# A change to a kernel

A Trainium2 kernel in Tile for eight cores. Each change is traced through the code before it is run; then its result is given, and at the end why.

## The inputs

From the reference program:

~~~python
kernel_name = 'mk_metaformer_d1_conv_nchw256_42d1e8'
~~~

The reference program's inputs, by name, type and shape, before any split over the cores:

~~~text
x: bfloat16 [4, 256, 64, 64]
L0_conv_wq: bfloat16 [64, 256]
L0_conv_bq: bfloat16 [64]
L0_conv_wk: bfloat16 [64, 256]
L0_conv_bk: bfloat16 [64]
L0_conv_wv: bfloat16 [256, 256]
L0_conv_bv: bfloat16 [256]
L0_ffn_attention_mask: bfloat16 [8, 1, 1, 4096]
L0_ffn_wr: bfloat16 [256, 1]
L0_ffn_br: bfloat16 [1]
L0_ffn_w1: bfloat16 [256, 1024]
L0_ffn_b1: bfloat16 [1024]
L0_ffn_w2: bfloat16 [1024, 256]
L0_ffn_b2: bfloat16 [256]
~~~

## The kernel

This version passes the check below. Lines that stand in the diff are not repeated here, as marked.

~~~python
from contextlib import ExitStack
import concourse.bass as bass
from concourse import mybir
from concourse.masks import make_identity
from concourse.libnrt import PhysicalAddress, get_dma_mask_from_physical, logical_to_physical_core_id
F32 = mybir.dt.float32
BF = mybir.dt.bfloat16
ALU = mybir.AluOpType
# ... lines 9 to 15 stand in the diff
ACT = mybir.EngineType.Activation
POOL = mybir.EngineType.Pool
SP = mybir.EngineType.SP
def route(arm, rank):
    phys = logical_to_physical_core_id(arm.logical - arm.logical % 8 + rank, arm.node_id_4)
    pa = PhysicalAddress.from_phys(phys, node_id=arm.node_id_4)
    return dict(pid=pa.pnc, routing_id=pa.rid, dma_engine_mask=get_dma_mask_from_physical(int(arm) % 128, phys))
def arrivals(arm, senders):
    me = int(arm) % 128
    base = arm.logical - arm.logical % 8
    total = 0
    for r in senders:
        src = logical_to_physical_core_id(base + r, arm.node_id_4)
        total += bin(get_dma_mask_from_physical(src, me)).count("1")
    return total
def input_shard_spec():
    return {"x": (("core_a", "core_b"), None, None, None)}
def kernel(tc, ins, outs):
    nc = tc.nc
    with tc.manual_schedule(engines={PE, DVE, ACT, POOL}):
        _kernel(tc, nc, ins, outs)
def _kernel(tc, nc, ins, outs):
    x, out = ins["x"], outs[0]
    wq, bq = ins["L0_conv_wq"], ins["L0_conv_bq"]
    wk = ins["L0_conv_wk"]
    wv, bv = ins["L0_conv_wv"], ins["L0_conv_bv"]
    wr, br = ins["L0_ffn_wr"], ins["L0_ffn_br"]
    w1, b1 = ins["L0_ffn_w1"], ins["L0_ffn_b1"]
    w2, b2 = ins["L0_ffn_w2"], ins["L0_ffn_b2"]
    pid_s = nc.sync.partition_id()
    pid_v = nc.vector.partition_id()
    half = pid_s % 2
    batch_v = pid_v // 2
    with ExitStack() as es:
        cp = es.enter_context(tc.sbuf_pool(name="const", bufs=1))
        wp = es.enter_context(tc.sbuf_pool(name="work", bufs=2))
        att = tc.sbuf_pool(name="att", bufs=1)
        at = att.__enter__()
        pre = tc.sbuf_pool(name="pre", bufs=1)
        pp = pre.__enter__()
        wvs = pp.tile([128, 2, 256], BF, name="wvs")
        nc.scalar.dma_start(out=wvs[:], in_=wv[:, :].rearrange("(t p) c -> p t c", p=128))
        wqk = pp.tile([128, 256], BF, name="wqk")
        nc.scalar.dma_start(out=wqk[0:64, :], in_=wk[:, :])
        nc.scalar.dma_start(out=wqk[64:128, :], in_=wq[:, :])
        xs = pp.tile([128, 2, 2048], BF, name="xs")
        for g in range(4):
            nc.sync.dma_start(
                out=xs[:, :, g * 512 : (g + 1) * 512].rearrange("p h (a b) -> p h a b", b=64),
                in_=x[0].rearrange("(h p) a b -> p h a b", p=128)[:, :, bass.ds(half * 32 + g * 8, 8), :],
            )
        bqd = cp.tile([128, 1], BF, name="bqd")
        nc.sync.dma_start(out=bqd[0:64, :], in_=bq[:].unsqueeze(1))
        nc.sync.dma_start(out=bqd[64:128, :], in_=bq[:].unsqueeze(1))
        bvb = cp.tile([128, 256], BF, name="bvb")
        nc.sync.dma_start(out=bvb[:], in_=bv[:].partition_broadcast(128))
        wrb = cp.tile([128, 256], BF, name="wrb")
        nc.sync.dma_start(out=wrb[:], in_=wr[:, 0].partition_broadcast(128))
        brb = cp.tile([128, 1], BF, name="brb")
        nc.sync.dma_start(out=brb[:], in_=br[:].partition_broadcast(128))
        w1s = cp.tile([128, 2, 1024], BF, name="w1s")
        nc.sync.dma_start(out=w1s[:], in_=w1[:, :].rearrange("(t p) h -> p t h", p=128))
        w2s = cp.tile([128, 8, 256], BF, name="w2s")
        nc.sync.dma_start(out=w2s[:], in_=w2[:, :].rearrange("(t p) d -> p t d", p=128))
        b1s = cp.tile([128, 8], BF, name="b1s")
        nc.sync.dma_start(out=b1s[:], in_=b1[:].rearrange("(t p) -> p t", p=128), allow_slow_non_contiguous=True)
        b2s = cp.tile([128, 2], BF, name="b2s")
        nc.sync.dma_start(out=b2s[:], in_=b2[:].rearrange("(t p) -> p t", p=128), allow_slow_non_contiguous=True)
        warm = cp.tile([128, 512], BF, name="warm")
        nc.vector.memset(warm[:], 0.0)
        warm2 = cp.tile([128, 1], BF, name="warm2")
        nc.scalar.activation(out=warm2[:], in_=warm[:, 0:1], func=ACTF.Exp)
        ident = cp.tile([128, 128], BF, name="ident")
        make_identity(nc, ident[:])
        ones = cp.tile([128, 128], BF, name="ones")
        nc.gpsimd.memset(ones[:], 1.0)
        nhalf = cp.tile([128, 8], F32, name="nhalf")
        nc.gpsimd.memset(nhalf[:], -0.5)
        kvo = [at.tile([128, KVW], BF, name=f"kvo{g}") for g in range(4)]
        kvr = [at.tile([128, KVW], BF, name=f"kvr{g}") for g in range(4)]
        for g in range(4):
            nc.gpsimd.memset(kvo[g][:, 0:1032].rearrange("p (a b) -> p a b", b=258)[:, :, 256:258], 1.0)
        def v_of(mt):
            t = (kvo if mt < 16 else kvr)[(mt % 16) // 4]
            return t[:, (mt % 4) * 258 : (mt % 4) * 258 + 257]
        def k_of(pair):
            t = (kvo if pair < 8 else kvr)[(pair % 8) // 2]
            return t[:, 1032 + (pair % 2) * 128 : 1032 + (pair % 2) * 128 + 128]
        qT = cp.tile([128, 2048], BF, name="qT")
        xT = at.tile([128, 16, 256], F32, name="xT")
        uT = cp.tile([128, 2, 2048], BF, name="uT")
        baseT = cp.tile([128, 2, 2048], BF, name="baseT")
        uu = cp.tile([128, 16, 256], BF, name="uu")
        bb = cp.tile([128, 16, 256], BF, name="bb")
        wmine = cp.tile([128, 16], F32, name="wmine")
        yT = cp.tile([128, 2, 2048], BF, name="yT")
        bank = es.enter_context(ExitStack())
        low = bank.enter_context(tc.psum_pool(name="ps_low", bufs=1, reuse_waits="tile"))
        upper = tc.psum_pool(name="ps_x", bufs=1, reuse_waits="tile")
        psx = upper.__enter__()
        turns = [0]
        def bank_tile(shape, dt, name, at=None):
            if at is None:
                at = turns[0] % 3
                turns[0] += 1
            return low.tile(shape, dt, name=name, tag=f"b{at}")
        for i in range(9):
            pw = bank_tile([128, 512], F32, "pw")
            nc.tensor.matmul(pw[:], lhsT=warm[:, 0:128], rhs=warm[:], start=True, stop=True)
        wb = cp.tile([128, 2, 384], BF, name="wb")
        x2 = pp.tile([128, 2, 2048], BF, name="x2")
        rstd = pp.tile([128, 16], F32, name="rstd")
        pst = bank_tile([128, 16, 2], F32, "pst", at=3)
        def square(g):
            sl = slice(g * 512, (g + 1) * 512)
            nc.vector.tensor_tensor(out=x2[:, 0, sl], in0=xs[:, 0, sl], in1=xs[:, 0, sl], op=ALU.mult)
            nc.scalar.activation(out=x2[:, 1, sl], in_=xs[:, 1, sl], func=ACTF.Square)
        def sums(g):
            for j in range(4 * g, 4 * g + 4):
                sj = slice(j * 128, (j + 1) * 128)
                for k, src in enumerate([xs, x2]):
                    for h in range(2):
                        nc.tensor.matmul(
# ... lines 139 to 156 stand in the diff
        for i, src in enumerate(wsrc):
            nc.vector.reduce_sum(rs[:, i : i + 1], src, axis=AX.X)
        nc.vector.tensor_scalar(out=rs[:], in0=rs[:], scalar1=1.0 / 256, scalar2=None, op0=ALU.mult)
        for i, src in enumerate(wsrc):
            nc.vector.tensor_scalar(
                out=wc[:, i, :], in0=src, scalar1=rs[:, i : i + 1], scalar2=256.0, op0=ALU.subtract, op1=ALU.mult
            )
        square(0)
        for h in range(2):
            pt = bank_tile([128, 384], BF, "pt")
            for i in range(3):
                nc.tensor.transpose(pt[:, i * 128 : (i + 1) * 128], wc[:, i, h * 128 : (h + 1) * 128], ident[:])
            nc.vector.tensor_copy(out=wb[:, h, :], in_=pt[:])
        def residual(g):
            px = bank_tile([128, 1024], BF, "px", at=g)
            for j in range(4):
                for h in range(2):
                    nc.tensor.transpose(
                        px[:, (j * 2 + h) * 128 : (j * 2 + h + 1) * 128],
                        xs[:, h, (g * 4 + j) * 128 : (g * 4 + j + 1) * 128], ident[:],
                    )
            nc.vector.tensor_tensor(
                out=xT[:, 4 * g : 4 * g + 4, :],
                in0=px[:].rearrange("p (a b) -> p a b", b=256),
                in1=bvb[:].unsqueeze(1).to_broadcast([128, 4, 256]),
                op=ALU.add,
            )
        def project(pr):
            ps = psx.tile([128, 2, 512], F32, name="psx", bufs=2)
            for j in range(2):
                sl = slice((pr * 2 + j) * 128, (pr * 2 + j + 1) * 128)
                for h in range(2):
                    nc.tensor.matmul(
                        ps[:, j, 0:384], lhsT=xs[:, h, sl], rhs=wb[:, h, :], start=(h == 0), stop=(h == 1)
                    )
            return pr, ps
        def evict(pr, ps):
            r2 = rstd[:, pr * 2 : pr * 2 + 2]
            kk = wp.tile([128, 2, 64], BF, name="kk", bufs=6)
            nc.vector.tensor_tensor(
                out=kk[:], in0=ps[:, :, 256:320], in1=r2.unsqueeze(2).to_broadcast([128, 2, 64]), op=ALU.mult
            )
            qq = wp.tile([128, 2, 2, 64], BF, name="qq", bufs=6)
            nc.vector.tensor_tensor(
                out=qq[:], in0=ps[:, :, 320:384].unsqueeze(2).to_broadcast([128, 2, 2, 64]),
                in1=r2.unsqueeze(2).unsqueeze(3).to_broadcast([128, 2, 2, 64]), op=ALU.mult,
            )
            for j in range(2):
                mt = pr * 2 + j
                nc.scalar.activation(
# ... lines 207 to 213 stand in the diff
                for j in range(2):
                    nc.tensor.transpose(
# ... lines 216 to 247 stand in the diff
                rank = arm.logical % 8
                for g in range(4):
                    cc.remote_dma(kvr[g][:], kvo[g][:], remote_sem=cc.sems[g], **route(arm, rank ^ 1))
                for g in range(4):
# ... lines 252 to 258 stand in the diff
            nc.vector.reduce_sum(wsum[:], wrb[:], axis=AX.X)
            nc.vector.tensor_scalar(out=wsum[:], in0=wsum[:], scalar1=1.0 / 256, scalar2=None, op0=ALU.mult)
            nc.vector.tensor_scalar(out=wrc[:], in0=wrb[:], scalar1=wsum[:], scalar2=None, op0=ALU.subtract)
            bnd = cp.tile([128, 1], F32, name="bnd")
            nc.vector.tensor_tensor_reduce(
                out=junk[:], in0=wrc[:], in1=wrc[:], scale=256.0, scalar=1e-30, op0=ALU.mult, op1=ALU.add,
# ... lines 265 to 286 stand in the diff
        def exchange():
            with tc.collective(replica_groups=GROUPS, shared_outs=[every[:]], sems=1) as cc:
                (recv,) = cc.sems
                n = cc.remote_dma_broadcast_einops(every[:], wmine[:], remote_sem=recv, repeat="R p f -> S p R f")
                cc.wait_inc(recv, n, acquire=[every[:]])
# ... lines 292 to 340 stand in the diff
        def scores(ch, b):
            s = pss.tile([128, 4, 512], F32, name="s")
            qs = slice(ch * 512, (ch + 1) * 512)
            for pr in range(2):
                for u in range(2):
                    nc.tensor.matmul(
                        s[:, pr * 2 + u, :], lhsT=k_of(b * 2 + pr)[u * 64 : u * 64 + 64, :],
                        rhs=qT[u * 64 : u * 64 + 64, qs], start=True, stop=True,
                    )
            pt = wp.tile([128, 4, 512], BF, name="pexp", bufs=3)
            for pr in range(2):
                nc.scalar.activation(
                    out=pt[:, pr * 2 : pr * 2 + 2, :], in_=s[:, pr * 2 : pr * 2 + 2, :], func=ACTF.Exp
                )
            return ch, b, pt
        def av(ch, b, pt):
            nonlocal acc
            if b == 0:
                acc = [bank_tile([128, 512], F32, f"acc{i}", at=i) for i in range(4)]
            order = [(j, nt) for j in range(4) for nt in range(4)]
            if b in (0, 7):
                order.sort(key=lambda o: o[1])
            for j, nt in order:
                mt = b * 4 + j
                nc.tensor.matmul(
                    acc[nt][:, 0:257], lhsT=pt[:, j, nt * 128 : (nt + 1) * 128], rhs=v_of(mt),
                    start=(mt == 0), stop=(mt == 31),
                )
        todo = [(ch, b) for ch in range(4) for b in range(8)]
        pend = scores(0, 0)
        for g in range(4):
            residual(g)
        later_constants()
        pre.__exit__(None, None, None)
        for nxt in todo[1:] + [None]:
            new = scores(*nxt) if nxt else None
            if nxt is None:
# ... lines 378 to 390 stand in the diff
            tc.psum_pool(name="ps_f", bufs=1, reuse_waits="tile") as psf,
        ):
            def flip(ch, src, dst, eng):
                cs = slice(ch * 512, (ch + 1) * 512)
                pu = psf.tile([128, 2, 512], BF, name="pu", bufs=2)
                for nt in range(4):
                    for h in range(2):
                        nc.tensor.transpose(
                            pu[:, h, nt * 128 : (nt + 1) * 128], src[:, ch * 4 + nt, h * 128 : (h + 1) * 128], ident[:]
                        )
                if eng is nc.scalar:
                    nc.scalar.copy(out=dst[:, :, cs], in_=pu[:])
                else:
                    nc.vector.tensor_copy(out=dst[:, :, cs], in_=pu[:])
            def ffn(ch):
                cs = slice(ch * 512, (ch + 1) * 512)
                hT = wp.tile([128, 8, 512], BF, name="hT")
                py = [psf.tile([128, 512], F32, name=f"py{dh}") for dh in range(2)]
                def back(ht):
                    for dh in range(2):
                        nc.tensor.matmul(
# ... lines 412 to 435 stand in the diff
                    )
                yield
            def threshold():
                wq = cp.tile([128, NROUND, 32], F32, name="wq")
                nc.vector.tensor_scalar(
                    out=wq[:, 0, :].rearrange("p (a b) -> p a b", b=16), in0=every[:, bass.ds(batch_v * 2, 2), :],
# ... lines 442 to 495 stand in the diff
                        return
# ... lines 497 to 556 stand in the diff
~~~

## The check

Each version is built for the chip and then run in the instruction-level simulator with its race detector on. The run must end, and the outputs must be finite and agree with the reference within bounds. A version can fail by a data race, a semaphore race, a deadlock, NaN or inf, wrong values, a read of memory that it has not written, or a refusal by the build. The simulator fills memory that was never written with NaN and refuses most reads of bytes that still belong to an earlier tile. Tile gives a tile its slot at its first write; tiles of one tag take their slots in the order in which the code first writes them, while other ready work may be reordered; a deadlock over slots is found when the kernel is built.

## Change 1, to the kernel above

~~~diff
--- before.py
+++ after.py
@@ -9,7 +9,9 @@
 ACTF = mybir.ActivationFunctionType
 AX = mybir.AxisListType
 GROUPS = [list(range(8))]
-NROUND = 6
+NROUND = 8
+NWAY = 8
+NT = NWAY - 1
 KVW = 4 * 258 + 2 * 128
 PE = mybir.EngineType.PE
 DVE = mybir.EngineType.DVE
@@ -139,18 +141,18 @@
                             pst[:, j, k : k + 1], lhsT=src[:, h, sj], rhs=ones[:, 0:1],
                             start=(j == 0 and k == 0 and h == 0), stop=(k == 1 and h == 1), skip_group_check=True,
                         )
-        def scales(g):
-            sl = slice(g * 4, g * 4 + 4)
-            t0 = wp.tile([128, 4], F32, name="t0")
+        def scales(a, b):
+            sl = slice(a, b)
+            t0 = wp.tile([128, b - a], F32, name=f"t0_{b - a}")
             nc.vector.tensor_copy(out=t0[:], in_=pst[:, sl, 0])
-            t1 = wp.tile([128, 4], F32, name="t1")
+            t1 = wp.tile([128, b - a], F32, name=f"t1_{b - a}")
             nc.vector.tensor_tensor(out=t1[:], in0=t0[:], in1=t0[:], op=ALU.mult)
-            t2 = wp.tile([128, 4], F32, name="t2")
+            t2 = wp.tile([128, b - a], F32, name=f"t2_{b - a}")
             nc.vector.scalar_tensor_tensor(
                 out=t2[:], in0=pst[:, sl, 1], scalar=256.0, in1=t1[:], op0=ALU.mult, op1=ALU.subtract
             )
             nc.vector.tensor_scalar(out=t2[:], in0=t2[:], scalar1=0.0, scalar2=65536e-6, op0=ALU.max, op1=ALU.add)
-            nc.gpsimd.tensor_tensor(out=rstd[:, sl], in0=t2[:], in1=nhalf[:, 0:4], op=ALU.pow)
+            nc.gpsimd.tensor_tensor(out=rstd[:, sl], in0=t2[:], in1=nhalf[:, 0 : b - a], op=ALU.pow)
         rs = cp.tile([128, 3], F32, name="rs")
         wc = pp.tile([128, 3, 256], BF, name="wc")
         wsrc = [wvs[:, 0, :], wvs[:, 1, :], wqk[:]]
@@ -207,7 +209,7 @@
                     out=v_of(mt)[:, 0:256], in_=ps[:, j, 0:256], func=ACTF.Copy, scale=rstd[:, mt : mt + 1]
                 )
             return kk, qq
-        def turn(g, kqs):
+        def turn(kqs):
             pk = bank_tile([128, 768], BF, "pk")
             for i, (kk, qq) in enumerate(kqs):
                 nc.tensor.transpose(pk[:, i * 128 : (i + 1) * 128], kk[:].rearrange("p a b -> p (a b)"), ident[:])
@@ -216,32 +218,39 @@
                         pk[:, 256 + (i * 2 + j) * 128 : 256 + (i * 2 + j + 1) * 128],
                         qq[:, j].rearrange("p a b -> p (a b)"), ident[:],
                     )
+            return pk
+        def unturn(g, pk):
             nc.vector.tensor_copy(out=kvo[g][:, 1032:1288], in_=pk[:, 0:256])
             nc.scalar.activation(
                 out=qT[:, g * 512 : (g + 1) * 512], in_=pk[:, 256:768], func=ACTF.Identity, bias=bqd[:], scale=1.0
             )
         sums(0)
-        scales(0)
+        scales(0, 4)
         pend = [project(0)]
         square(1)
         sums(1)
-        scales(1)
+        scales(4, 8)
+        square(2)
+        square(3)
+        sums(2)
+        sums(3)
+        kqs = []
         pend.append(project(1))
-        kqs = []
-        for p in range(2, 8):
+        kqs.append(evict(*pend.pop(0)))
+        scales(8, 16)
+        pend.append(project(2))
+        kqs.append(evict(*pend.pop(0)))
+        pks = []
+        for p in range(3, 8):
+            pend.append(project(p))
+            if p % 2:
+                pks.append(turn(kqs[p - 3 : p - 1]))
             kqs.append(evict(*pend.pop(0)))
-            if p < 4:
-                square(p)
-                sums(p)
-                scales(p)
-            pend.append(project(p))
-            if p >= 4 and p % 2 == 0:
-                turn(p // 2 - 2, kqs[:2])
-                kqs = kqs[2:]
-        for _ in range(2):
-            kqs.append(evict(*pend.pop(0)))
-        turn(2, kqs[:2])
-        turn(3, kqs[2:])
+            if p % 2 == 0:
+                unturn(p // 2 - 2, pks[p // 2 - 2])
+        kqs.append(evict(*pend.pop(0)))
+        unturn(2, pks[2])
+        unturn(3, turn(kqs[6:8]))
         upper.__exit__(None, None, None)
         with tc.collective(replica_groups=GROUPS, shared_outs=[t[:] for t in kvr], sems=4, stream="kv") as cc:
             for arm in tc.SwitchCoreId([POOL], n=128):
@@ -252,7 +261,7 @@
                     cc.wait_inc(cc.sems[g], arrivals(arm, [rank ^ 1]), acquire=[kvr[g][:]])
         def later_constants():
             nc.gpsimd.iota(
-                jj[:], pattern=[[1, 15]], base=1, channel_multiplier=0, allow_small_or_imprecise_dtypes=True
+                jj[:], pattern=[[1, NT]], base=1, channel_multiplier=0, allow_small_or_imprecise_dtypes=True
             )
             nc.vector.tensor_copy(out=brf[:], in_=brb[:])
             wsum = cp.tile([128, 1], F32, name="wsum")
@@ -265,22 +274,15 @@
                 accum_out=bnd[:],
             )
             nc.gpsimd.tensor_tensor(out=bnd[:], in0=bnd[:], in1=nhalf[:, 0:1], op=ALU.pow)
-            nc.vector.reciprocal(out=bnd[:], in_=bnd[:])
-            babs = cp.tile([128, 1], F32, name="babs")
-            nc.vector.tensor_scalar(out=babs[:], in0=brf[:], scalar1=-1.0, scalar2=None, op0=ALU.mult)
-            nc.vector.tensor_tensor(out=babs[:], in0=babs[:], in1=brf[:], op=ALU.max)
-            nc.vector.scalar_tensor_tensor(
-                out=bnd[:], in0=bnd[:], scalar=1.01, in1=babs[:], op0=ALU.mult, op1=ALU.add
-            )
-            nc.vector.reciprocal(out=binv[:], in_=bnd[:])
-            nc.vector.tensor_scalar(out=binv[:], in0=binv[:], scalar1=1.0 / 2.02, scalar2=None, op0=ALU.mult)
-            nc.vector.tensor_scalar(out=grid[:], in0=jj[:], scalar1=1.0 / 16, scalar2=None, op0=ALU.mult)
+            nc.vector.tensor_scalar(out=binv[:], in0=bnd[:], scalar1=1.0 / 2.02, scalar2=None, op0=ALU.mult)
+            nc.vector.tensor_scalar(out=grid[:], in0=jj[:], scalar1=1.0 / NWAY, scalar2=None, op0=ALU.mult)
             nc.vector.memset(lo0[:], 0.0)
-        jj = cp.tile([128, 15], F32, name="jj")
-        grid = cp.tile([128, 15], F32, name="grid")
+        jj = cp.tile([128, NT], F32, name="jj")
+        grid = cp.tile([128, NT], F32, name="grid")
         brf = cp.tile([128, 1], F32, name="brf")
         wrc = cp.tile([128, 256], F32, name="wrc")
         junk = cp.tile([128, 256], F32, name="junk")
+        junka = cp.tile([128, 256], BF, name="junka")
         binv = cp.tile([128, 1], F32, name="binv")
         lo0 = cp.tile([128, 1], F32, name="lo0")
         every = cp.tile([128, 8, 16], F32, name="every")
@@ -292,49 +294,59 @@
         def post(ch, acc):
             last = ch == 3
             lr = wp.tile([128, 4], F32, name="lr")
-            tt = at.tile([128, 4, 256], F32, name="tt", bufs=2)
-            mv = wp.tile([128, 4, 2], F32, name="mv")
+            tt = cp.tile([128, 4, 256], F32, name="tt", bufs=2)
+            mean = wp.tile([128, 4], F32, name="mean")
+            rsd = wp.tile([128, 4], F32, name="rsd")
             dot = wp.tile([128, 4], F32, name="dot")
-            pj = wp.tile([128, 4, 256], F32, name="pj", bufs=1)
+            s1 = wp.tile([128, 4], F32, name="s1")
+            s2 = wp.tile([128, 4], F32, name="s2")
             ve = wp.tile([128, 4], F32, name="ve")
             sl = slice(ch * 4, ch * 4 + 4)
-            def moments(nt):
-                bs = wp.tile([128, nc.vector.BN_STATS_DIM], F32, name="bs")
-                nc.vector.bn_stats(out=bs[:], in_=tt[:, nt, :])
-                nc.vector.bn_aggr(out=mv[:, nt, :], in_=bs[:])
-            def scale(a, b):
-                nc.vector.tensor_scalar(out=ve[:, a:b], in0=mv[:, a:b, 1], scalar1=1e-5, scalar2=None, op0=ALU.add)
-                nc.gpsimd.tensor_tensor(out=ve[:, a:b], in0=ve[:, a:b], in1=nhalf[:, a:b], op=ALU.pow)
             for nt in range(4):
-                nc.vector.reciprocal(out=lr[:, nt : nt + 1], in_=acc[nt][:, 256:257])
+                c = slice(nt, nt + 1)
+                nc.vector.reciprocal(out=lr[:, c], in_=acc[nt][:, 256:257])
                 nc.vector.scalar_tensor_tensor(
-                    out=tt[:, nt, :], in0=acc[nt][:, 0:256], scalar=lr[:, nt : nt + 1], in1=xT[:, ch * 4 + nt, :],
-                    op0=ALU.mult, op1=ALU.add,
+                    out=tt[:, nt, :], in0=acc[nt][:, 0:256], scalar=lr[:, c], in1=xT[:, ch * 4 + nt, :],
+                    op0=ALU.mult, op1=ALU.add, accum_out=s1[:, c],
                 )
+                nc.scalar.activation(out=junka[:], in_=tt[:, nt, :], func=ACTF.Square, accum_out=s2[:, c])
                 if last:
-                    nc.gpsimd.tensor_tensor(out=pj[:, nt, :], in0=tt[:, nt, :], in1=wrc[:], op=ALU.mult)
-                    moments(nt)
-                    if nt == 2:
-                        scale(0, 3)
-            if last:
-                scale(3, 4)
-            else:
+                    nc.vector.tensor_tensor_reduce(
+                        out=junk[:], in0=tt[:, nt, :], in1=wrc[:], scale=1.0, scalar=0.0, op0=ALU.mult, op1=ALU.add,
+                        accum_out=dot[:, c],
+                    )
+            if not last:
                 for nt in range(4):
-                    nc.gpsimd.tensor_tensor(out=pj[:, nt, :], in0=tt[:, nt, :], in1=wrc[:], op=ALU.mult)
-                    moments(nt)
-                scale(0, 4)
-            nc.vector.reduce_sum(dot[:], pj[:], axis=AX.X)
-            nc.vector.tensor_tensor(out=dot[:], in0=dot[:], in1=ve[:], op=ALU.mult)
-            nc.vector.tensor_scalar(out=wmine[:, sl], in0=dot[:], scalar1=brf[:], scalar2=None, op0=ALU.add)
+                    nc.vector.tensor_tensor_reduce(
+                        out=junk[:], in0=tt[:, nt, :], in1=wrc[:], scale=1.0, scalar=0.0, op0=ALU.mult, op1=ALU.add,
+                        accum_out=dot[:, nt : nt + 1],
+                    )
+            nc.vector.tensor_tensor(out=ve[:], in0=s1[:], in1=s1[:], op=ALU.mult)
+            nc.vector.scalar_tensor_tensor(
+                out=ve[:], in0=s2[:], scalar=256.0, in1=ve[:], op0=ALU.mult, op1=ALU.subtract
+            )
+            nc.vector.tensor_scalar(out=ve[:], in0=ve[:], scalar1=0.0, scalar2=65536e-5, op0=ALU.max, op1=ALU.add)
+            nc.gpsimd.tensor_tensor(out=rsd[:], in0=ve[:], in1=nhalf[:, 0:4], op=ALU.pow)
+            nc.vector.scalar_tensor_tensor(
+                out=wmine[:, sl], in0=dot[:], scalar=256.0, in1=rsd[:], op0=ALU.mult, op1=ALU.mult
+            )
             if last:
                 exchange()
-            for nt in range(4):
-                ti = ch * 4 + nt
-                nc.vector.tensor_scalar(
-                    out=uu[:, ti, :], in0=tt[:, nt, :], scalar1=mv[:, nt, 0:1], scalar2=ve[:, nt : nt + 1],
-                    op0=ALU.subtract, op1=ALU.mult,
-                )
-            nc.gpsimd.tensor_tensor(out=bb[:, sl, :], in0=uu[:, sl, :], in1=tt[:], op=ALU.add)
+            def normalise():
+                nc.vector.tensor_scalar(out=mean[:], in0=s1[:], scalar1=1.0 / 256, scalar2=None, op0=ALU.mult)
+                nc.vector.tensor_scalar(out=rsd[:], in0=rsd[:], scalar1=256.0, scalar2=None, op0=ALU.mult)
+                for nt in range(4):
+                    ti = ch * 4 + nt
+                    nc.vector.tensor_scalar(
+                        out=uu[:, ti, :], in0=tt[:, nt, :], scalar1=mean[:, nt : nt + 1], scalar2=rsd[:, nt : nt + 1],
+                        op0=ALU.subtract, op1=ALU.mult,
+                    )
+                    yield
+                nc.gpsimd.tensor_tensor(out=bb[:, sl, :], in0=uu[:, sl, :], in1=tt[:], op=ALU.add)
+            if last:
+                return normalise()
+            for _ in normalise():
+                pass
         upper = tc.psum_pool(name="ps_s", bufs=1, reuse_waits="tile")
         pss = upper.__enter__()
         acc = None
@@ -378,13 +390,13 @@
                 upper.__exit__(None, None, None)
             av(*pend)
             if pend[1] == 7:
-                post(pend[0], acc)
+                tail = post(pend[0], acc)
             pend = new
         bank.close()
         att.__exit__(None, None, None)
-        ap_ = es.enter_context(tc.sbuf_pool(name="gat", bufs=1))
         outv = out.rearrange("b (h p) y x -> b p h (y x)", p=128)
-        alls = [ap_.tile([128, 2, 8, 512], BF, name=f"all{ch}") for ch in range(4)]
+        gat = es.enter_context(tc.sbuf_pool(name="gat", bufs=1))
+        alls = [gat.tile([128, 2, 8, 512], BF, name=f"all{ch}") for ch in range(4)]
         mw = cp.tile([128, 16], BF, name="mw")
         gw = cp.tile([128, 2048], BF, name="gw")
         with (
@@ -412,24 +424,28 @@
                             py[dh][:], lhsT=w2s[:, ht, dh * 128 : (dh + 1) * 128], rhs=hT[:, ht, :],
                             start=(ht == 0), stop=(ht == 7),
                         )
+                        yield
                 for ht in range(8):
-                    ph = psf.tile([128, 512], F32, name="ph", bufs=2)
+                    ph = psf.tile([128, 512], F32, name="ph", bufs=3)
                     for h in range(2):
                         nc.tensor.matmul(
                             ph[:], lhsT=w1s[:, h, ht * 128 : (ht + 1) * 128], rhs=uT[:, h, cs], start=(h == 0), stop=(h == 1)
                         )
-                    nc.scalar.activation(
-                        out=hT[:, ht, :], in_=ph[:], func=ACTF.Gelu_apprx_tanh, bias=b1s[:, ht : ht + 1], scale=1.0
-                    )
+                        if h == 1:
+                            nc.scalar.activation(
+                                out=hT[:, ht, :], in_=ph[:], func=ACTF.Gelu_apprx_tanh, bias=b1s[:, ht : ht + 1], scale=1.0
+                            )
+                        yield
                     if ht == 4 and ch < 3:
                         flip(ch + 1, uu, uT, nc.scalar)
+                        yield
                     if ht > 1:
-                        back(ht - 2)
-                    yield
+                        yield from back(ht - 2)
                 if ch < 3:
                     flip(ch + 1, bb, baseT, nc.vector)
-                back(6)
-                back(7)
+                    yield
+                yield from back(6)
+                yield from back(7)
                 for dh in range(2):
                     nc.scalar.activation(
                         out=yT[:, dh, cs], in_=py[dh][:], func=ACTF.Identity, bias=b2s[:, dh : dh + 1], scale=1.0
@@ -442,54 +458,59 @@
                     scalar1=binv[:], scalar2=0.5, op0=ALU.mult, op1=ALU.add,
                 )
                 wn = cp.tile([128, 16], F32, name="wn")
+                wfull = cp.tile([128, 16], F32, name="wfull")
                 lo = lo0
                 for r in range(NROUND):
-                    cm = wp.tile([128, 15, 32], BF, name="cm")
+                    cm = wp.tile([128, NT, 32], BF, name="cm")
                     nc.vector.scalar_tensor_tensor(
-                        out=cm[:], in0=wq[:, r, :].unsqueeze(1).to_broadcast([128, 15, 32]), scalar=lo[:],
-                        in1=grid[:].unsqueeze(2).to_broadcast([128, 15, 32]), op0=ALU.subtract, op1=ALU.is_gt,
-                    )
-                    cnt = wp.tile([128, 15], BF, name="cnt")
+                        out=cm[:], in0=wq[:, r, :].unsqueeze(1).to_broadcast([128, NT, 32]), scalar=lo[:],
+                        in1=grid[:].unsqueeze(2).to_broadcast([128, NT, 32]), op0=ALU.subtract, op1=ALU.is_gt,
+                    )
+                    cnt = wp.tile([128, NT], BF, name="cnt")
                     with nc.allow_low_precision(reason="counts up to 32 are exact"):
                         nc.vector.reduce_sum(cnt[:], cm[:], axis=AX.X)
                     yield
                     lo16 = wp.tile([128, 1], F32, name="lo16")
-                    nc.vector.tensor_scalar(out=lo16[:], in0=lo[:], scalar1=16.0, scalar2=None, op0=ALU.mult)
+                    nc.vector.tensor_scalar(out=lo16[:], in0=lo[:], scalar1=float(NWAY), scalar2=None, op0=ALU.mult)
                     if r + 1 < NROUND:
                         nc.vector.tensor_scalar(
-                            out=wq[:, r + 1, :], in0=wq[:, r, :], scalar1=16.0, scalar2=None, op0=ALU.mult
+                            out=wq[:, r + 1, :], in0=wq[:, r, :], scalar1=float(NWAY), scalar2=None, op0=ALU.mult
                         )
                     else:
                         nc.vector.tensor_scalar(
                             out=wn[:], in0=wmine[:], scalar1=binv[:], scalar2=0.5, op0=ALU.mult, op1=ALU.add
                         )
                         nc.vector.tensor_scalar(
-                            out=wn[:], in0=wn[:], scalar1=16.0**NROUND, scalar2=None, op0=ALU.mult
-                        )
-                    pc = psf.tile([128, 15], F32, name="pc")
+                            out=wfull[:], in0=wmine[:], scalar1=brf[:], scalar2=None, op0=ALU.add
+                        )
+                        nc.vector.tensor_scalar(
+                            out=wn[:], in0=wn[:], scalar1=float(NWAY) ** NROUND, scalar2=None, op0=ALU.mult
+                        )
+                    pc = psf.tile([128, NT], F32, name="pc", tag="pm")
                     nc.tensor.matmul(pc[:], lhsT=ones[:], rhs=cnt[:], start=True, stop=True)
-                    ind = wp.tile([128, 15], F32, name="ind")
+                    ind = wp.tile([128, NT], F32, name="ind")
                     lo2 = wp.tile([128, 1], F32, name="lo2")
                     nc.vector.tensor_scalar(
                         out=ind[:], in0=pc[:], scalar1=2046.5, scalar2=lo16[:], op0=ALU.is_gt, op1=ALU.add, accum_out=lo2[:]
                     )
                     lo = lo2
                 nc.vector.scalar_tensor_tensor(
-                    out=mw[:], in0=wn[:], scalar=lo[:], in1=wmine[:], op0=ALU.is_gt, op1=ALU.mult
+                    out=mw[:], in0=wn[:], scalar=lo[:], in1=wfull[:], op0=ALU.is_gt, op1=ALU.mult
                 )
-            def gated(ch):
-                cs = slice(ch * 512, (ch + 1) * 512)
-                pg = psf.tile([128, 512], F32, name="pg")
+            pgs = {}
+            def gate(ch):
+                pgs[ch] = pg = psf.tile([128, 512], F32, name="pg", tag="pm")
                 for nt in range(4):
                     ti = ch * 4 + nt
                     nc.tensor.matmul(
                         pg[:, nt * 128 : (nt + 1) * 128], lhsT=mw[:, ti : ti + 1].to_broadcast([128, 128]), rhs=ident[:],
                         start=True, stop=True,
                     )
-                for dh in range(2):
-                    z = alls[ch][:, dh, 0, :]
-                    nc.vector.tensor_tensor(out=z, in0=yT[:, dh, cs], in1=pg[:], op=ALU.mult)
-                    nc.vector.tensor_tensor(out=z, in0=z, in1=baseT[:, dh, cs], op=ALU.add)
+            def zed(ch, dh):
+                cs = slice(ch * 512, (ch + 1) * 512)
+                z = alls[ch][:, dh, 0, :]
+                nc.vector.tensor_tensor(out=z, in0=yT[:, dh, cs], in1=pgs[ch][:], op=ALU.mult)
+                nc.vector.tensor_tensor(out=z, in0=z, in1=baseT[:, dh, cs], op=ALU.add)
             def run(gen, n=99):
                 for _ in range(n):
                     if next(gen, 0) == 0:
@@ -497,60 +518,67 @@
             with tc.collective(
                 replica_groups=GROUPS, shared_outs=[a[:] for a in alls], sems=8
             ) as cc:
-                seen = []
-                def ship(pieces):
+                pieces = [(ch, dh) for ch in range(4) for dh in range(2)]
+                def rest(arm, ch, dh):
+                    t1 = slice(2048 + ch * 512, 2048 + (ch + 1) * 512)
+                    ts = slice(ch * 512, (ch + 1) * 512)
+                    cc.wait_inc(cc.sems[ch * 2 + dh], arrivals(arm, range(1, 8)), acquire=[alls[ch][:, dh, 1:8, :]])
+                    nc.sync.dma_start(out=outv[0, :, dh, t1], in_=alls[ch][:, dh, 1, :])
+                    for b in range(1, 4):
+                        nc.sync.dma_start(
+                            out=outv[b, :, dh, :].rearrange("p (a n) -> p a n", a=2)[:, :, ts],
+                            in_=alls[ch][:, dh, 2 * b : 2 * b + 2, :],
+                        )
+                def ship(k):
+                    ch, dh = pieces[k]
                     for arm in tc.SwitchCoreId([POOL, SP], n=128):
                         rank = arm.logical % 8
                         if rank:
-                            for ch, dh in pieces:
-                                cc.remote_dma(
-                                    alls[ch][:, dh, rank, :], alls[ch][:, dh, 0, :], remote_sem=cc.sems[ch * 2 + dh],
-                                    **route(arm, 0),
-                                )
+                            cc.remote_dma(
+                                alls[ch][:, dh, rank, :], alls[ch][:, dh, 0, :], remote_sem=cc.sems[k], **route(arm, 0)
+                            )
                             continue
-                        if not seen:
+                        if k == 0:
                             cc.wait_entry_barrier(synchronizes=[a[:] for a in alls])
-                        for ch, dh in pieces:
-                            ts = slice(ch * 512, (ch + 1) * 512)
-                            nc.sync.dma_start(out=outv[0, :, dh, ts], in_=alls[ch][:, dh, 0, :])
-                        for ch, dh in pieces:
-                            t1 = slice(2048 + ch * 512, 2048 + (ch + 1) * 512)
-                            ts = slice(ch * 512, (ch + 1) * 512)
-                            cc.wait_inc(
-                                cc.sems[ch * 2 + dh], arrivals(arm, range(1, 8)), acquire=[alls[ch][:, dh, 1:8, :]]
-                            )
-                            nc.sync.dma_start(out=outv[0, :, dh, t1], in_=alls[ch][:, dh, 1, :])
-                            for b in range(1, 4):
-                                nc.sync.dma_start(
-                                    out=outv[b, :, dh, :].rearrange("p (a n) -> p a n", a=2)[:, :, ts],
-                                    in_=alls[ch][:, dh, 2 * b : 2 * b + 2, :],
-                                )
-                    seen.append(1)
+                        nc.sync.dma_start(
+                            out=outv[0, :, dh, ch * 512 : (ch + 1) * 512], in_=alls[ch][:, dh, 0, :]
+                        )
+                        if k:
+                            rest(arm, *pieces[k - 1])
+                        if k == 7:
+                            rest(arm, ch, dh)
                 flip(0, uu, uT, nc.scalar)
                 flip(0, bb, baseT, nc.vector)
                 th = threshold()
-                f = ffn(0)
-                run(f, 6)
-                run(th, 1)
-                run(f, 2)
-                run(th, 1)
-                run(f)
-                f = ffn(1)
-                for _ in range(NROUND - 2):
-                    run(f, 2)
+                fs = (step for ch in range(4) for step in ffn(ch))
+                def spare():
+                    next(tail, None)
+                run(fs, 22)
+                for r in range(NROUND):
                     run(th, 1)
-                run(f)
-                f = ffn(2)
-                run(f, 1)
+                    spare()
+                    run(fs, 5)
                 run(th)
-                gated(0)
-                gated(1)
-                ship([(0, 0), (0, 1), (1, 0), (1, 1)])
-                run(f)
-                f = ffn(3)
-                run(f, 2)
-                gated(2)
-                ship([(2, 0), (2, 1)])
-                run(f)
-                gated(3)
-                ship([(3, 0), (3, 1)])
+                gate(0)
+                for _ in range(4):
+                    spare()
+                zed(0, 0)
+                ship(0)
+                zed(0, 1)
+                ship(1)
+                run(fs, 6)
+                gate(1)
+                for dh in range(2):
+                    zed(1, dh)
+                    ship(2 + dh)
+                done = 22 + 5 * NROUND + 6
+                run(fs, 35 * 3 + 4 - done)
+                gate(2)
+                for dh in range(2):
+                    zed(2, dh)
+                    ship(4 + dh)
+                gate(3)
+                run(fs)
+                for dh in range(2):
+                    zed(3, dh)
+                    ship(6 + dh)
~~~

### Trace

1. The diff, in order:
   - Constants: NROUND 6→8, NWAY 8, NT 7.
   - `scales(a, b)`: t0/t1/t2 tags keyed by width, reads `pst[:, a:b]`.
   - `turn`/`unturn` split: banks b0–b2 through `bank_tile`, `kvo`, `qT`; the projection loop is reordered.
   - `later_constants`: NT-wide `jj`, `grid`; `binv` without the bias term; new `junka`.
   - `post`: `tt` moves from `at` to `cp`; new `mean`, `rsd`, `s1`, `s2`; `normalise` becomes a generator, held in `tail` for ch 3.
   - `gat` pool renamed.
   - `ffn`: many more yields, `ph` bufs 3.
   - `threshold`: NT shapes, `wfull`, `pc` on tag "pm".
   - `gated` splits into `gate` (tag "pm") and `zed`.
   - `ship(k)` handles one piece; `rest` trails by one; the driver is rewritten in step counts.

2. Scales and projection. `scales(8, 16)` reads 8 columns and `nhalf[:, 0 : b - a]` needs 8; `nhalf` is [128, 8]. Does each `evict` follow its rstd? Pairs 0 and 1 need columns 0–3 (`scales(0, 4)`), pairs 2 and 3 need 4–7, pairs 4–7 need 8–15. `scales(8, 16)` is traced after `evict(1)` and before `evict(2)`, so every rstd column comes ahead of its use.

3. Loop p=3..7. On entry kqs has 2 entries and pend holds pair 2.
   - p=3: project 3, `turn(kqs[0:2])`, evict 2.
   - p=4: project 4, evict 3, `unturn(0, pks[0])`.
   - p=5: `kqs[2:4]` exists (2 and 3), evict 4.
   - p=7: `kqs[4:6]` exists, evict 6.
   - After: evict 7, `unturn(2, pks[2])`, `turn(kqs[6:8])`.

   Two `psx` slots hold at most two live pairs, since an evict precedes the next project. Each pk is read one or two pairs after its writing, and the b0–b2 rotation returns to a bank only after that. `pst` sits on b3 and is next displaced by `residual(3)`. No slot cycle appears.

4. Is the arithmetic in `post` still right? `ve` = 256·s2 − s1² + 65536e-5 = 65536(var+1e-5), so rsd = 1/(256σ). `wmine` = dot·256·rsd = dot/σ. The bias comes back in `wfull`, which feeds only the final product. `bnd` after pow is 1/(16‖w‖), so `binv`·`wmine` lies within ±0.496 and +0.5 stays in (0,1). 8 rounds of 8 ways equal 6 rounds of 16: 2^24 both. `float(NWAY) ** NROUND` matches the scaling of `lo`. These values agree with the old scheme.

5. Tail lifetime. The ch 3 generator reads `tt`, `s1`, `rsd` after `att.__exit__`; `tt` is now in `cp`, so it outlives `att`. `xT`, in `att`, is read only inside `post`, before the exit. `normalise` takes five `next` calls: four for uu[12..15], a fifth for `bb`. The driver calls `spare()` once per round, so the fifth falls in round r=4, after 22+5·4 = 42 ffn steps. `flip(3, uu, ...)` occurs in the third ffn, past step 70. The write comes first.

6. PSUM of ps_f: `pu` 2 banks, `py0` and `py1` one each, `ph` 3, "pm" 1: 8 banks of 2 KiB, which is all that the Trainium skill's PSUM page gives. Could tag "pm" deadlock? `pc` of round 7 is read by the `ind` operation in `run(th)`, before `gate(0)`; `gate(1)` follows both `zed(0, ·)`; `gate(2)` follows both `zed(1, ·)`; `gate(3)` follows both `zed(2, ·)`. Readers always precede the next first write.

7. The yields of one `ffn(ch)` with ch<3 have to be counted, because the driver relies on them. Each ht gives 2 yields from `for h in range(2)`; ht==4 adds one after `flip`; ht>1 adds 2 from `back`. Running totals: ht0 2, ht1 4, ht2 8, ht3 12, ht4 17, ht5 21, ht6 25, ht7 29. The `flip(ch + 1, bb, ...)` yield is 30. `back(6)` gives 31 and 32, `back(7)` 33 and 34. Then the `yT[:, dh, cs]` activations run, then the last yield, 35. This agrees with `35 * 3 + 4`. Code after yield 34 runs only on the 35th `next`.

8. Is `yT` of each chunk written before its `zed`? `run` calls `next` n times, and a yield returns None, which is not 0, so each counts as one step.
   - Chunk 0: `run(fs, 22)` plus 8·5 = 62 steps at `zed(0, 0)`. The yT writes of chunk 0 came on step 35. Written.
   - Chunk 1: `run(fs, 6)` brings the total to 68, which is also `done = 22 + 5 * NROUND + 6`. Chunk 1 covers steps 36–70, so step 68 is its offset 33: `back(7)` with dh=0 has been traced, dh=1 has not, and the activations into `yT[:, dh, 512:1024]` come on step 70.

   Then `gate(1)` and `zed(1, dh)` run: `in0=yT[:, dh, cs]` with cs = 512:1024.

9. Does something else write those bytes? `yT` is made by `cp.tile([128, 2, 2048], BF, name="yT")` with no memset, and the only writer in the printed lines is the activation at the end of `ffn`. Could Tile's dependencies bring the write forward? They follow the traced order, in which the read comes first, so the later write on step 70 is ordered after the read. DVE and ACT are both in `manual_schedule(engines={PE, DVE, ACT, POOL})` as well. The read at `zed(1, 0)` therefore takes 512 columns of `yT` that nothing has written, on every schedule. The tile gets its slot at its first write, in ffn(0), after `pre` and `att` have closed. Its chunk 1 bytes are then either never written (NaN) or those of an earlier tile.

10. Remaining places.
    - `zed(2)` comes at 68 + (109 − 68) = 109 steps, beyond 105, so chunk 2 of `yT` is written; `zed(3)` follows `run(fs)`.
    - `baseT` chunk 1 is flipped at offset 30 of ffn(0), step 30, and is in place.
    - Semaphores in `ship(k)`: `cc.sems[k]` on the senders and `cc.sems[ch * 2 + dh]` in `rest` are the same index. k==7 also drains its own piece, so all eight are waited for once.
    - `zed` has one PSUM operand, `pgs[ch]`, and one in SBUF, which the PSUM page allows for VectorE.
    - `scalar_tensor_tensor` with `accum_out` in `post`: the Trainium skill does not say whether that form takes one; nothing printed forbids it.

11. Weighing. The certain fault is in step 9: `zed(1, 0)` reads `yT[:, 0, 512:1024]` two ffn steps before its activation is traced. It needs no race and no particular timing. NaN in the shipped piece would be its consequence if those bytes are fresh, but the read of unwritten memory is met first. The forecast is a failure by a read of memory never written or still another tile's.

Verdict before the run: it reads memory that it has not written, or goes out of bounds (chance of passing: 4 in 100).

### Result

The version read memory that it had not written, or went out of bounds.

~~~text
concourse.bass_interp.WorkerFailure: Worker process crashed during simulation: 2 (exit code 1), 3 (exit code 1), 4 (exit code 1), 5 (exit code 1), 6 (exit code 1), 8 (exit code 1)
Worker 2 raised RuntimeError: Attempt to read data for sbuf tensor yT_171 (id: 37) accessed memory that's uninitialized
(The other workers' errors are in this exception's `raised`, and on stderr.)
~~~

## Trying a fix

Steps 7 to 9 find it. The message's `yT_171` is the tile `yT`: `zed(1, 0)` reads columns 512:1024 at step 68, while their activations come on step 70. `run(fs, 6)` must become 8, and `done` must follow it to keep the total of 109.

~~~diff
--- before.py
+++ after.py
@@ -567,10 +567,10 @@
                 zed(0, 1)
                 ship(1)
-                run(fs, 6)
+                run(fs, 8)
                 gate(1)
                 for dh in range(2):
                     zed(1, dh)
                     ship(2 + dh)
-                done = 22 + 5 * NROUND + 6
+                done = 22 + 5 * NROUND + 8
                 run(fs, 35 * 3 + 4 - done)
                 gate(2)
~~~

The total before `gate(1)` becomes 22 + 40 + 8 = 70, so both activations into chunk 1 of `yT` are traced before either `zed(1, dh)`. The next run takes 39 steps and still ends at 109, past 105. No tile or bank is added. The risk is a second fault behind the crash, in the eight `ship` calls or in the new `post` arithmetic; the printed lines show none. Chance of passing: 88 in 100.

The patched version passed the check.

The pass confirms that two more steps before `gate(1)` supply chunk 1 of `yT`, and that no other fault stops the check; the patched version was not run on a chip. The patch cures the fault. It gives up only the placing of `gate(1)`, both `zed(1, dh)` and their `ship(2 + dh)` ahead of the last two steps of `ffn(1)`. The counts for chunks 0, 2 and 3 need no mending.

## Why change 1 failed

The rule comes from how Tile orders work: an operation that fills a tile must be traced before the one that reads it, since dependencies are built in traced order and a later write is only placed after the read. Before the change, a bare `run(f)` ended `ffn(1)` ahead of `gated(1)`, so no count had to be right. A chip would multiply leftover SBUF bytes into the shipped piece and give wrong output (not run).

The trace in hindsight. Steps 7, 8 and 9 decided it, and their counts and conclusion hold. Step 2 is false where it says "`scales(8, 16)` is traced after `evict(1)`". The code runs `evict(*pend.pop(0))` for pair 0, then `scales(8, 16)`, then `project(2)`, then the evict of pair 1. Its conclusion on columns 8–15 stands. Step 3's "Each pk is read one or two pairs after its writing" is false for the fourth, which `unturn(3, turn(kqs[6:8]))` reads at once; the conclusion on the banks stands. Step 1's "`gat` pool renamed" is false: the pool keeps `name="gat"`, and only the Python variable changes from `ap_` to `gat`. The message agrees with step 9: the bytes were never written. The patched version's pass settles for the build and the simulator the doubt about `accum_out` in step 10. No second fault showed, and the deciding steps rested on no left-out line.

To carry over. When a driver advances a generator by fixed step counts, count the yields up to the line that writes each chunk and compare that with the steps made before the chunk's first reader is traced.
